# A change to a kernel

A Trainium2 kernel in raw Bass for eight cores. Each change is traced through the code before it is run; then its result is given, and at the end why.

## The inputs

The reference program's inputs, by name, type and shape, before any split over the cores:

~~~text
L0_attn_a_x: float32 [4, 512, 256]
L0_attn_a_qkv_w: float32 [16, 48]
L0_attn_a_conv_w0: float32 [8, 1, 3, 3]
L0_attn_a_conv_b0: float32 [8]
L0_attn_a_conv_w1: float32 [8, 1, 3, 3]
L0_attn_a_conv_b1: float32 [8]
L0_attn_a_proj_w: float32 [16, 16]
L0_attn_a_proj_b: float32 [16]
L0_attn_a_ln_w: float32 [16]
L0_attn_a_ln_b: float32 [16]
L0_attn_b_w_qkv: float32 [768, 256]
L0_attn_b_b_qkv: float32 [768]
L0_ffn_gate_W_packed: int32 [2048, 128]
L0_ffn_gate_scales: float32 [2048, 8]
L0_ffn_up_W_packed: int32 [2048, 128]
L0_ffn_up_scales: float32 [2048, 8]
L0_ffn_down_W_packed: int32 [256, 1024]
L0_ffn_down_scales: float32 [256, 64]
~~~

## The kernel

This version passes the check below. Parts that the changes do not touch are left out, as marked.

~~~python
from collections import namedtuple
from contextlib import ExitStack
import numpy as np
import concourse.bass as bass
from concourse import mybir
P = 128
CORES = 8
PAIR = 2
ROWS, D = 512, 256
RT = ROWS // P
OWN = ROWS // PAIR
QT = OWN // P
GRP = 32
OGRP = GRP // PAIR
KT = D // P
CH = 16
HCH = CH // 2
WIN = 8
HALVES = D // (WIN * CH)
WG = RT * HALVES
BLK = WIN * HCH
F = 2048
NCH = F // P
QB = 32
NH, HD = 16, 16
HG = P // HD
OW = 2 * HD + 1
CHUNK = 6
PR = 3
EPS = 1e-5
ROOT_BITS, ROOT_LINE, ROOT_CUBE, ROOT_LAST = 0x5F202000, 1.6808161, 0.70257502, 0.375
NEG = -1e30
X_EXP = 11
W_EXP = 12
SPLIT_BITS = 15
I_EXP = -8
WB_EXP = 6
MAX_EXP = 8
MQK, MKQ = 2 * P, P // PAIR
C_ID = 0
C_MQK = C_ID + P
C_MKQ = C_MQK + MQK
C_COS = C_MKQ + MKQ
C_SIN = C_COS + ROWS
C_ALL = C_SIN + ROWS
QK_STRIP = {1: (0, 512), 0: (512, 256)}
KQ_STRIP = {3: (0, 64), 0: (64, 256), 1: (320, 192), 2: (512, 128)}
STRIPS = 640
PAD = MKQ
SIDE = PAD + STRIPS // 2
KEYS_OF = ({0: (0, P), 1: (1, 0)}, {0: (0, 2 * P), 1: (1, P), 2: (1, 2 * P), 3: (0, 0)})
PICKED = 4
MATRICES = ("gate", "up", "down")
QUARTERS = 4
PIECE = F // QUARTERS
PIECES = ((0, 0), (1, 0), (2, 0), (0, 1), (1, 1), (2, 1), (0, 2), (1, 2), (2, 2), (0, 3), (1, 3), (2, 3))
READY = {piece: n + 1 for n, piece in enumerate(PIECES)}
EARLY = 5
SIGNALS = """
# ... lines 60 to 73 left out
LASTING = """
x_taken x_rows_in attn_b_weights_in a_back0 a_back1 codes_in0 codes_in1 codes_in2 codes_decoded codes_widened weight_lo_ready x_out_stored
""".split() + [f"scales_in{n}" for n in range(len(PIECES))]
ROW_SIGNALS = "var_ready rstd_ready xn_ready xt_ready xt_evacuated xt_lo_ready dve_chain".split()
FEED_SIGNALS = ROW_SIGNALS + """
# ... lines 79 to 81 left out
def program(nc, x, x_rows, a_qkv_blocks, a_shifted_blocks, a_proj_blocks, a_taps, a_conv_bias, a_proj_w, a_rows,
# ... lines 83 to 86 left out
    ALU = mybir.AluOpType
    ACT = mybir.ActivationFunctionType
    AX = mybir.AxisListType
    ctx = ExitStack()
    with ctx:
        def sb(name, shape, dt=f32):
            return ctx.enter_context(nc.sbuf_tensor(name, shape, dt))
        s = {}
        for name in SIGNALS + LASTING:
            s[name] = ctx.enter_context(nc.semaphore(name))
        shared = s
        def signals_of(stage, names):
            own = {name: ctx.enter_context(nc.semaphore(f"{name}_{stage}")) for name in names}
            return {**shared, **own}
# ... lines 101 to 105 left out
        cos_t = con[:, C_COS:C_COS + ROWS]
        sin_t = con[:, C_SIN:C_SIN + ROWS]
# ... lines 108 to 122 left out
        wb_hi = sb("wb_hi", [P, KT, 5, NH * HD], f16)
        wb_lo = sb("wb_lo", [P, KT, 5, NH * HD], f16)
# ... lines 125 to 144 left out
        xh, xl = (row_memory[:, (6 + n) * ROWS:(7 + n) * ROWS].bitcast(f16).rearrange("p (k r) -> p k r", k=KT)
                  for n in range(2))
# ... lines 147 to 150 left out
        PRODUCTS = 2 * WG * WIN * WIN * HCH
        CODES_AT = PRODUCTS
        QKV_AT = CODES_AT + 3 * F + 3 * F // 4
        TEMPS_AT = QKV_AT + 2 * F
# ... lines 155 to 170 left out
        banks = ctx.enter_context(nc.psum_tensor("banks", [P, 8, 512], f32))
        def bank(i, n=1):
            return banks[:, i:i + n, :].rearrange("p a b -> p (a b)")
        def chain(eng, sem):
            count = [0]
            def link(ins):
                count[0] += 1
                ins.then_inc(sem, 1)
                eng.wait_ge(sem, count[0])
            return link
        def ln_gather(s, dve, link, tiles):
            for j in tiles:
                ins = nc.vector.bn_aggr(mv[:, j, :], stats[:, j, :])
            link(ins)
            here = slice(tiles[0], tiles[-1] + 1)
            nc.vector.tensor_scalar(veps[:, here], mv[:, here, 1], EPS, 2.0 ** (-2 * X_EXP), ALU.add, ALU.mult
                                    ).then_inc(s["var_ready"], 1)
        def end_stats(dve, link, n):
            for j in range(n * QT, (n + 1) * QT):
                dve.wait_ge(first_feed["f_done"], j + 1)
                ins = nc.vector.bn_stats(stats[:, j, :], X[:, j, :])
            link(ins)
            ln_gather(second_rows, dve, link, range(n * QT, (n + 1) * QT))
        def ln_root(s, pool, tiles, n=0):
            pool.wait_ge(s["var_ready"], n + 1)
            here = slice(tiles[0], tiles[-1] + 1)
            nc.gpsimd.tensor_tensor(rstd[:, here], veps[:, here], half_neg[:, here], ALU.pow).then_inc(s["rstd_ready"], 1)
        def ln_apply(s, dve, src, tiles, n=0):
            dve.wait_ge(s["rstd_ready"], n + 1)
            for j in tiles:
                nc.vector.tensor_scalar(xn[:, j, :], src[:, j, :], mv[:, j, 0:1], rstd[:, j:j + 1],
                                        ALU.subtract, ALU.mult).then_inc(s["xn_ready"], 1)
        def keep_clock(o, count):
            for _ in range(count):
                nc.tensor.matmul(o, w_hi[0][:, F - P:F], w_hi[0][:, F - ROWS:F], start=True, stop=True)
        def turned_bank(n, kt):
            return bank((6, 4)[n] + kt)
        def transpose_rows(s, pe, columns, tiles, n=0):
            for j in tiles:
                pe.wait_ge(s["xn_ready"], j + 1)
                for kt in range(KT):
                    ins = nc.tensor.transpose(turned_bank(n, kt)[:, j * P:(j + 1) * P], columns(xn[:, j, :], kt), ident)
            ins.then_inc(s["xt_ready"], 1)
# ... lines 214 to 233 left out
        R = 3
# ... lines 235 to 238 left out
        LAG = 2
# ... lines 240 to 258 left out
        def wb_piece(w, n):
            return w.rearrange("p k n -> p (k n)")[:, n * D * KT:(n + 1) * D * KT]
        wb_parts = [w[:].rearrange("p k w n -> p k (w n)") for w in (wb_hi, wb_lo)]
        def window_view(t, br, which=None):
            v = t[:, :, which, :] if which is not None else t.rearrange("p a b c -> p a (b c)")
            v = v.rearrange("p a (b c) -> p a b c", c=HCH)
            return v if br == 0 else v.rearrange("p a b c -> p b a c")
        def by_channel(br, g):
            if br:
                return tuple(qk_cols[:, w, g] for w in range(2))
            return tuple(qkv_rows[:, g, w, :].rearrange("p (c t) -> p c t", t=WIN) for w in range(2))
        def by_token(br, which):
            if br:
                return v_cols[:, :, which, :].rearrange("p a (t c) -> p t a c", c=HCH)
            return qkv_rows[:, :, 2 + which, :].rearrange("p g (t c) -> p g t c", c=HCH)
        SIGN_LOW, SIGN_HIGH = 0x08080808, -0x7F7F7F80
        SMALL = 0x1C1C1C1C
# ... lines 276 to 291 left out
        def widen_codes(act, n):
            act.wait_ge(s["codes_decoded"], n + 1)
            if n >= 2:
                act.wait_ge(s["weight_lo_ready"], n - 1)
            nc.scalar.activation(mag[n % 2][:], mag8[n % 2][:].bitcast(f8), ACT.Copy, scale=2.0 ** FLOAT8_EXP
                                 ).then_inc(s["codes_widened"], 1)
        def piece_of(w, n):
            m, c2 = PIECES[n]
            if m < 2:
                return w[m][:].rearrange("p (k f) -> p k f", k=KT)[:, :, c2 * PIECE:(c2 + 1) * PIECE]
            return w[m][:, 2 * c2 * PIECE:2 * (c2 + 1) * PIECE].rearrange("p (c e h) -> p e c h", e=2, h=D)
# ... lines 303 to 318 left out
        LATE_AT = dict(zip(range(2, NCH), range(EARLY, len(PIECES))))
        WB_AT, WB_PIECES = NCH - 6, 5
        HALVED = {0: (0, 1, 2, 3), 3: (1, 2, 3)}
        def halved_by(stage, n):
            return sum(len(HALVED.get(t, ())) for t in range(stage)) + HALVED[stage].index(n) + 1
        def halve(dve, stage):
            for n in HALVED[stage]:
                dve.wait_ge(s["a_product"], WG * stage + 2 * n + 2)
                lower, upper = (prod[stage % 2][:, x * HCH // 2:(x + 1) * HCH // 2, 2 * n:2 * n + 2].rearrange(
                    "p c g b -> p c (g b)") for x in range(2))
                nc.vector.tensor_tensor(lower, lower, upper, ALU.add).then_inc(s["a_halved"], 1)
# ... lines 330 to 349 left out
        def second_half(t, f, m):
            return t[BLK:].rearrange("p f (i a r) -> p f a i r", a=WIN, r=4)[:, f, 4 * m:4 * m + 4]
        def second_turned(f, m):
            return bank(6 + m)[BLK:].rearrange("p (a f i r) -> p f a i r", f=2, i=16, r=4)[:, f]
        def add_attention(dve, n):
            dve.wait_ge(s["x_rows_in"], 16)
            dve.wait_ge(s[f"a_back{n}"], 16 * QT)
            for j in range(n * QT, (n + 1) * QT):
                nc.vector.tensor_tensor(X[:, j], X[:, j], a_back[:, j], ALU.add).then_inc(s["x_taken"], 1)
        def prepare():
            def sync(sp):
                def load_scale(n):
                    m, c2 = PIECES[n]
                    cols = slice(c2 * PIECE, (c2 + 1) * PIECE)
                    sp.dma_start(scale[m][:, 2 * cols.start:2 * cols.stop],
                                 split_scales[m][:, 2 * cols.start:2 * cols.stop].unsqueeze(1).broadcast_to(
                                     [D // QB, QB // 2, 2 * PIECE])).then_inc(s[f"scales_in{n}"], 16)
                def attn_a(dst, src):
                    sp.dma_start(dst, src).then_inc(s["attn_a_weights_in"], 16)
                for j in range(RT):
                    sp.dma_start(X[:, j], x[0, j * P:(j + 1) * P]).then_inc(s[f"a_x_in{j}"], 16)
# ... lines 371 to 398 left out
                for j in range(RT):
                    dst = scratch[:, j * P * CH:(j + 1) * P * CH].rearrange("c (p w) -> p c w", w=CH)
                    sp.wait_ge(s["a_tok_ready"], j + 1)
                    sp.dma_start(dst, t4[:, j]).then_inc(s[f"a_stored{j // QT}"], 16)
                for o in range(PAIR):
                    sp.wait_ge(s[f"a_stored{o}"], 16 * QT)
                    for t in range(QT):
                        sp.dma_start(a_back[:, QT * o + t],
                                     back[t * CH // QT:(t + 1) * CH // QT, o * OGRP:(o + 1) * OGRP]
                                     ).then_inc(s[f"a_back{o}"], 16)
            def gpsimd(pool):
                nc.gpsimd.memset(half_neg[:], -0.5).then_inc(s["constants_set"], 1)
                nc.gpsimd.memset(zeros[:], 0.0).then_inc(s["constants_set"], 1)
                nc.gpsimd.memset(ones[:], 1.0).then_inc(s["constants_set"], 1)
                nc.gpsimd.memset(two_rows[:], 0.0).then_inc(s["constants_set"], 1)
                pool.wait_ge(s["constants_set"], 4)
                for n in (0, GRP):
                    nc.gpsimd.memset(two_rows[n:n + 1], 1.0).then_inc(s["constants_set"], 1)
                pool.wait_ge(s["constants_set"], 6)
                for n in range(2):
                    pool.wait_ge(s["a_var_ready"], n + 1)
                    here = slice(n * QT, (n + 1) * QT)
                    nc.gpsimd.tensor_tensor(a_rstd[:, here], a_veps[:, here], half_neg[:, here], ALU.pow
                                            ).then_inc(s["a_rstd_ready"], 1)
                pool.wait_ge(s["weight_lo_ready"], 1)
                pool.wait_ge(s["attn_a_weights_in"], 16 * 5)
                xt3 = xna[:].rearrange("p j (t c) -> p (j t) c", c=CH)
                nc.gpsimd.tensor_tensor(xt3, xt3, lb.unsqueeze(1).broadcast_to([P, RT * CH, CH]), ALU.add
                                        ).then_inc(s["a_xn_biased"], 1)
# ... lines 428 to 588 left out
            def vector(dve):
                link = chain(dve, s["dve_chain_a"])
                nc.vector.memset(w_hi[0][:, F - ROWS:F], 0.0).then_inc(s["clock_words_set"], 1)
                def taps_of(br, tap):
                    return conv[:, br, tap, :].unsqueeze(1).broadcast_to([P, WIN, HCH])
# ... lines 594 to 624 left out
                def scale_max_own():
                    dve.wait_ge(s["scale_max_turned"], 1)
                    link(nc.vector.tensor_reduce(smax_own[:], bank(3)[0:3, 0:P], AX.X, ALU.max))
                    nc.vector.tensor_scalar(smax_diag[:], ident[0:3, 0:3], smax_own[:, 0:1], None, ALU.mult
                                            ).then_inc(s["scale_max_spread"], 1)
                def take_projected():
                    dve.wait_ge(s["conv_bias_projected"], 1)
                    nc.vector.tensor_tensor(pb_, pb_, bank(5)[:, 0:CH], ALU.add).then_inc(s["conv_bias_taken"], 1)
                def centre_projection():
# ... lines 634 to 642 left out
                    for n, row in enumerate((pb_, pb_w[:])):
                        link(nc.vector.tensor_copy(bias_parts[:, n], row))
                        nc.vector.tensor_tensor(bias_parts[GRP:GRP + 1, n], row[GRP:GRP + 1], bias_parts[GRP:GRP + 1, n],
                                                ALU.subtract).then_inc(s["a_bias_ready"], 1)
                def scale_powers():
                    dve.wait_ge(s["scale_max_all"], 1)
                    nc.vector.tensor_scalar(gmax[:], bank(3)[:, P:P + 3], 1e-30, None, ALU.max
                                            ).then_inc(s["scale_max_taken"], 1)
                    dve.wait_ge(s["scale_max_taken"], 1)
                    link(nc.vector.tensor_scalar(pow2[:].bitcast(i32), gmax[:].bitcast(i32), 0x7F800000, None,
                                                 ALU.bitwise_and))
                    link(nc.vector.reciprocal(rpow2[:], pow2[:]))
                    link(nc.vector.tensor_scalar(rpow2[:], rpow2[:], 2.0 ** W_EXP, None, ALU.mult))
                def split():
                    high, low = (split_pair[:, :, x] for x in range(2))
                    link(nc.vector.tensor_tensor(raw_scales, raw_scales, rpow2[:].unsqueeze(2).broadcast_to([P, 3, P]),
                                                 ALU.mult))
                    link(nc.vector.tensor_scalar(split_part, raw_scales, 2.0 ** SPLIT_BITS + 1, None, ALU.mult))
                    link(nc.vector.tensor_tensor(low_f32, split_part, raw_scales, ALU.subtract))
                    link(nc.vector.tensor_tensor(high, split_part, low_f32, ALU.subtract))
                    nc.vector.tensor_tensor(low, raw_scales, high, ALU.subtract).then_inc(s["scales_split"], 1)
                def softmax(br):
                    s64 = score[br][:].rearrange("p g i j -> p (g i) j")
                    S = bank(br).rearrange("p (w j) -> p w j", j=WIN)
                    dve.wait_ge(s["a_summed"], 4 * (br + 1))
                    link(nc.vector.tensor_reduce(smx[br][:], S, AX.X, ALU.max))
                    nc.vector.tensor_tensor(s64, S, smx[br][:].unsqueeze(2).broadcast_to([P, WG * WIN, WIN]),
                                            ALU.subtract).then_inc(s["a_score_shifted"], 1)
                def probabilities(br):
                    s64 = score[br][:].rearrange("p g i j -> p (g i) j")
                    r = rsum[br][:].rearrange("p g i -> p (g i)")
                    dve.wait_ge(s["a_exp_ready"], br + 1)
                    link(nc.vector.tensor_reduce(r, s64, AX.X, ALU.add))
                    link(nc.vector.reciprocal(r, r))
                    nc.vector.tensor_tensor(s64, s64, r.unsqueeze(2).broadcast_to([P, WG * WIN, WIN]), ALU.mult
                                            ).then_inc(s["a_prob_ready"], 1)
                    dve.wait_ge(s["a_prob_ready"], br + 1)
# ... lines 680 to 703 left out
                TH = RT * CH // 2
                full = [P, TH, CH]
                def half_of(t, m):
                    return t[:, m * RT * D // 2:(m + 1) * RT * D // 2].rearrange("p (t c) -> p t c", c=CH)
# ... lines 708 to 751 left out
        def gate_bank(i):
            return bank((0, 1, 6)[i % 3])
        def up_bank(i):
            return bank((2, 3, 7)[i % 3])
        def feed_forward(last):
# ... lines 757 to 760 left out
            G = ROWS // rows
            NST = NCH // G
            per_bank = tiles // 2
            def down_tile(j):
                return bank(4 + j // per_bank)[:, j % per_bank * D:(j % per_bank + 1) * D]
            def sync(sp):
                if not last:
                    sp.wait_ge(s["a_summed"], 16)
                    sp.wait_ge(s["a_back1"], 16 * QT)
                    sp.dma_start(wb32, b_qkv_t.rearrange("(k p) w n -> p k (w n)", p=P)
                                 ).then_inc(s["b_weights_f32_in"], 16)
                if last:
                    sp.wait_ge(s["f_done"], tiles)
                    sp.dma_start(out.rearrange("(j p) w -> p j w", p=P), xn[:, 0:tiles]
                                 ).then_inc(s["x_out_stored"], 16)
                    sp.wait_ge(s["x_out_stored"], 16)
            def gpsimd(pool):
                for n, these in enumerate(parts):
                    ln_root(s, pool, these, n)
            def scalar(act):
# ... lines 781 to 783 left out
                for n, these in enumerate(parts):
                    act.wait_ge(s["xt_ready"], n + 1)
                    cols = slice(these[0] * P, (these[-1] + 1) * P)
                    for kt in range(KT):
                        nc.scalar.copy(xh[:, kt, cols], turned_bank(n, kt)[:, cols]).then_inc(s["xt_evacuated"], 1)
                def gelu(i):
                    act.wait_ge(s["gate_ready"], i + 1)
                    if i >= 2:
                        act.wait_ge(s["inter_ready"], i - 1)
                    nc.scalar.activation(gl[i % 2], gate_bank(i), ACT.Gelu_apprx_tanh, scale=c_ge[:, 0:1]
                                         ).then_inc(s["gelu_ready"], 1)
                def inter_hi(i):
                    act.wait_ge(s["inter_ready"], i + 1)
                    if i >= R:
                        act.wait_ge(s["down_used"], i - R + 1)
                    nc.scalar.copy(ih[i % R], inter[i % R]).then_inc(s["inter_hi_ready"], 1)
# ... lines 800 to 811 left out
            def tensor(pe):
# ... lines 813 to 818 left out
                def even_and_odd(r, kt):
                    return r.rearrange("p (m k) -> p k m", k=KT)[:, kt]
                transpose_rows(s, pe, even_and_odd, parts[0])
                keep_clock(bank(0), 1)
                def hidden(m, i, o, part=None):
                    cols = slice(0, rows) if part is None else slice(part[0] * P, (part[-1] + 1) * P)
                    for g in range(G):
# ... lines 826 to 882 left out
            def vector(dve):
                link = chain(dve, s["dve_chain"])
                def row_stats(these):
                    for j in these:
                        dve.wait_ge(s["x_taken"], j + 1)
                        ins = nc.vector.bn_stats(stats[:, j, :], X[:, j, :])
                    link(ins)
                def low_parts(n):
                    cols = slice(parts[n][0] * P, (parts[n][-1] + 1) * P)
                    for kt in range(KT):
                        dve.wait_ge(s["xt_evacuated"], KT * n + kt + 1)
                        nc.vector.tensor_tensor(xl[:, kt, cols], turned_bank(n, kt)[:, cols], xh[:, kt, cols],
                                                ALU.subtract).then_inc(s["xt_lo_ready"], 1)
                if last:
                    ln_gather(s, dve, link, parts[0])
# ... lines 898 to 914 left out
                def inter_lo(i):
                    dve.wait_ge(s["inter_hi_ready"], i + 1)
                    if i >= R:
                        dve.wait_ge(s["down_used"], i - R + 1)
                    nc.vector.tensor_tensor(il[i % R], inter[i % R], ih[i % R], ALU.subtract
                                            ).then_inc(s["inter_lo_ready"], 1)
# ... lines 921 to 941 left out
                def rows_end(j):
                    dve.wait_ge(s["down_finished"], j // per_bank + 1)
                    nc.vector.scalar_tensor_tensor((xn if last else X)[:, j], down_tile(j), c_dn[:, 0:1], X[:, j],
                                                   ALU.mult, ALU.add).then_inc(s["f_done"], 1)
# ... lines 946 to 954 left out
        va = part([P, RT, NH, OW + 1], f16)
        qf = part([P, 4, ROWS])
        rsin = part([P, 4, ROWS])
        rh = part([P, 4, ROWS], f16)
        rl = part([P, 4, ROWS], f16)
        def turn_bank(t, swap):
            if t == 3:
                return bank(5)[:, swap * OWN:(swap + 1) * OWN]
            return bank((0, 2, 6)[t] + swap)
        def turn_of(t):
            return t // 2, (0, 1, 1, 0)[t]
        def wide(which):
            return ROWS if which else OWN
        def by_core(v):
            return v.rearrange("p (o c k) -> p o c k", o=PAIR, k=OGRP)
        def in_order(v):
            return v.rearrange("p (c o k) -> p o c k", o=PAIR, k=OGRP)
        def own_rows(v):
            return v.rearrange("p (c o k) -> p o c k", o=PAIR, k=OGRP)[:, 0]
        vf = part([P, RT, NH, HD])
        pt = [part([P, 2, STRIPS // 2]) for _ in range(PR)]
        padded = part([P, 2 * PR, 2, SIDE], f16)
        ph_w, pl_w = ([padded[:, x * PR + n] for n in range(PR)] for x in range(2))
        ph, pl = ([w[:, :, PAD:] for w in ws] for ws in (ph_w, pl_w))
        nmax = sb("nmax", [P, NH * QT])
        mxh = sb("mxh", [2 * QT, 2, 2, P], f16)
        rec = sb("rec", [P, QT, CHUNK])
        osc = sb("osc", [P, QT, CHUNK, HD])
        ring = 2
        steps = NH + 2
        AHEAD = 5
        PAIRED = 4
        SHARED = 3
        halves = [range(QT), range(QT, RT)]
        PICK_ORDER = ((0, 0), (1, 0), (1, 1), (1, 2), (1, 3), (0, 2))
        def pick_bank(which, n):
            return bank(n) if which else bank(4 + n // 2)
        def max_bank(q):
            return bank(2) if q else bank(4)
        def score_base(n):
            return ring * (n % 2) if n < PAIRED else 0
        def out_bank(c):
            return bank((6, 7, 3)[c])[:, 0:QT * CHUNK * OW].rearrange("p (j n c) -> p j n c", j=QT, c=OW)
        def column_bank():
            return bank(4, 2)
        def attention_b():
            s = second_rows
            def sync(sp):
                sp.wait_ge(first_feed["down_finished"], 2)
                sp.dma_start(ks[64:67], ring_rows[0:3]).then_inc(s["b_max_row_in"], 16)
                sp.dma_start(qs[64:65], ring_rows[3:4, :, 0:OWN]).then_inc(s["b_max_row_in"], 16)
                def spill_out(t):
                    g, which = turn_of(t)
                    first = (PICKED, HG)[g]
                    rows = slice(HD * first % P, P)
                    for lo, src, ready in ((0, rh, "b_hi_ready"), (1, rl, "b_lo_ready")):
                        sp.wait_ge(s[ready], t + 1)
                        sp.dma_start(spill[which, first:HG * (g + 1), lo, :, 0:wide(which)],
                                     src[rows, t, 0:wide(which)]).then_inc(s[f"b_spilled{t}"], 16)
                def stack(t):
# ... lines 1015 to 1019 left out
                    dst = (qs, ks)[which]
                    sp.dma_start(dst[0:2 * HD, heads, :], both).then_inc(stacked, 16)
                    if which:
                        sp.dma_start(dst[2 * HD:4 * HD, heads, :], both).then_inc(stacked, 16)
                    else:
                        for c, lo in ((2, 1), (3, 0)):
# ... lines 1026 to 1032 left out
                def max_row(q):
                    max_in = s[f"b_max_in{q % 2}"]
                    if q >= 2:
                        sp.wait_ge(max_in, 32 * (q // 2))
                    for lo in range(2):
                        sp.wait_ge(s["b_max_lo"] if lo else s["b_max_hi"], q + 1)
                        sp.dma_start(qs[65 + lo:66 + lo, 2 * q:2 * q + 2, :].rearrange(
                            "o n (t r) -> o (n t) r", r=P), mxh[:, q % 2, lo, :]).then_inc(max_in, 16)
                spill_out(2)
                max_row(0)
                spill_out(3)
                stack(2)
                max_row(1)
                stack(3)
                for q in range(2, NH // 2):
                    max_row(q)
            def gpsimd(pool):
                for n in range(2):
                    ln_root(s, pool, halves[n], n)
                nc.gpsimd.memset(va[:, :, :, 2 * HD:2 * HD + 1], 1.0).then_inc(s["b_heads_set"], 1)
                nc.gpsimd.memset(padded[:, :, :, 0:PAD].rearrange("p n s c -> p (n s) c"), 0.0
                                 ).then_inc(s["b_pads_set"], 1)
                pool.wait_ge(s["b_heads_set"], 1)
                pool.wait_ge(s["b_pads_set"], 1)
                for t in range(4):
                    w = wide(turn_of(t)[1])
                    pool.wait_ge(s["b_hi_ready"], t + 1)
                    nc.gpsimd.tensor_tensor(rl[:, t, 0:w], qf[:, t, 0:w], rh[:, t, 0:w], ALU.subtract
                                            ).then_inc(s["b_lo_ready"], 1)
                for n in range(NH):
                    if n == 2:
                        pool.wait_ge(s["b_vhi_ready"], 1)
                        nc.gpsimd.tensor_tensor(va[:, :, :, HD:2 * HD], vf, va[:, :, :, 0:HD], ALU.subtract
                                                ).then_inc(s["b_vlo_ready"], 1)
                    pool.wait_ge(s["b_phi_ready"], n + 1)
                    if n >= PR:
                        pool.wait_ge(s["b_av_done"], n - PR + 1)
                    mine = slice(0, 1 if n >= NH - SHARED else 2)
                    nc.gpsimd.tensor_tensor(pl[n % PR][:, mine], pt[n % PR][:, mine], ph[n % PR][:, mine], ALU.subtract
                                            ).then_inc(s["b_plo_ready"], 1)
            def scalar(act):
# ... lines 1074 to 1079 left out
                def parts_hi(t):
                    w = wide(turn_of(t)[1])
                    act.wait_ge(s["b_rope_ready"], t + 1)
                    nc.scalar.copy(rh[:, t, 0:w], qf[:, t, 0:w]).then_inc(s["b_hi_ready"], 1)
                def max_hi(q):
                    act.wait_ge(s["b_max_t_ready"], q + 1)
                    if q >= 2:
                        act.wait_ge(s[f"b_max_in{q % 2}"], 32 * (q // 2))
                    nc.scalar.activation(mxh[:, q % 2, 0, :], max_bank(q)[0:2 * QT, 0:P], ACT.Copy,
                                         scale=2.0 ** -MAX_EXP).then_inc(s["b_max_hi"], 1)
                parts_hi(0)
                parts_hi(1)
                for k, (which, n) in enumerate(PICK_ORDER):
# ... lines 1093 to 1095 left out
                    dst = ks[0:4 * HD, n] if which else qs[0:4 * HD, n:n + 2].rearrange("p n r -> p (n r)")
                    nc.scalar.copy(dst, pick_bank(which, n)[0:4 * HD]).then_inc(s["b_picked_out"], 1)
                max_hi(0)
                parts_hi(3)
                def probabilities(n):
                    act.wait_ge(s["b_kq_ready"], n + 1)
                    if n >= PR:
                        act.wait_ge(s["b_plo_ready"], n - PR + 1)
                    nc.scalar.activation(pt[n % PR].rearrange("p s c -> p (s c)"), column_bank()[:, 0:STRIPS], ACT.Exp,
                                         scale=float(HD) ** -0.5).then_inc(s["b_exp_ready"], 1)
                def probabilities_hi(n):
                    act.wait_ge(s["b_exp_ready"], n + 1)
                    if n >= PR:
                        act.wait_ge(s["b_av_done"], n - PR + 1)
                    nc.scalar.copy(ph[n % PR], pt[n % PR]).then_inc(s["b_phi_ready"], 1)
# ... lines 1111 to 1115 left out
                act.wait_ge(s["b_v_out"], 1)
                act.wait_ge(s["b_heads_set"], 1)
                nc.scalar.copy(va[:, :, :, 0:HD], vf).then_inc(s["b_vhi_ready"], 1)
                for n in range(2, NH):
                    if n % 2 == 0 and n // 2 + 1 < NH // 2:
# ... lines 1121 to 1123 left out
            def tensor(pe):
                def by_half(r, kt):
                    return r[:, kt * P:(kt + 1) * P]
                keep_clock(bank(0), 4)
                transpose_rows(s, pe, by_half, halves[0])
                keep_clock(bank(0), 1)
                def three(o, left, right, half=None):
                    n = 0
                    for a, b_, ready in ((0, 0, "xt_evacuated"), (1, 0, None), (0, 1, "xt_lo_ready")):
                        for kt in range(KT):
                            if half is not None and ready:
                                pe.wait_ge(s[ready], KT * half + kt + 1)
                            ins = nc.tensor.matmul(o, left(a, kt), right(b_, kt),
                                                   start=n == 0, stop=n == 3 * KT - 1)
                            n += 1
                    return ins
                def project(t, swaps=(0, 1)):
                    g, which = turn_of(t)
                    for swap in swaps:
                        three(turn_bank(t, swap)[:, 0:wide(which)],
                              lambda a, kt: (wb_hi, wb_lo)[a][:, kt, 2 * which + swap, g * P:(g + 1) * P],
                              lambda a, kt: (xh, xl)[a][:, kt, :] if which else own_rows((xh, xl)[a][:, kt, :]),
                              half=t if t < 2 and swap == 0 else None).then_inc(s["b_qk_projected"], 1)
                project(0)
                transpose_rows(s, pe, by_half, halves[1], 1)
                project(1)
                project(2)
                def project_values(j):
                    three(bank(6 + j // 2)[:, (j % 2) * D:(j % 2 + 1) * D],
                          lambda a, kt: (xh, xl)[a][:, kt, j * P:(j + 1) * P],
                          lambda a, kt: (wb_hi, wb_lo)[a][:, kt, 4, :]).then_inc(s["b_v_ready"], 1)
                for k, (which, n) in enumerate(PICK_ORDER):
                    pe.wait_ge(s["b_rope_sum"], 4 if which and n >= 2 else 2)
                    w = wide(which)
                    for m in range(1 if which else 2):
                        for lo, (src, ready) in enumerate(((rh, "b_hi_ready"), (rl, "b_lo_ready"))):
                            pe.wait_ge(s[ready], 1 + which)
                            ins = nc.tensor.matmul(pick_bank(which, n)[0:4 * HD, m * w:(m + 1) * w],
                                                   picks[:, n + m, which, lo, :], src[:, which, 0:w],
                                                   start=lo == 0, stop=lo == 1)
                    ins.then_inc(s["b_picked"], 1)
                def row_scores(n):
                    if n < PICKED:
                        pe.wait_ge(s["b_picked_out"], (3, 5, 6, 6)[n])
                    if n == PICKED:
                        pe.wait_ge(s["b_stacked0"], 16 * 5)
                    if n == HG:
                        pe.wait_ge(s["b_stacked1"], 16 * 5)
                    S = bank(score_base(n), ring)
                    for k, (t, (o, w)) in enumerate(QK_STRIP.items()):
                        if n >= 2:
                            pe.wait_ge(s["b_max_taken"], QT * (n - 1 if n > PAIRED else n - 2) + k + 1)
                        nc.tensor.matmul(S[:, o:o + w], qs[0:65, n, t * P:(t + 1) * P], ks[0:65, n, 0:w],
                                         start=True, stop=False, skip_group_check=True)
                        nc.tensor.matmul(S[:, o + w - MQK:o + w], eye_bf, mask_qk,
                                         start=False, stop=True, skip_group_check=True
                                         ).then_inc(s["b_qk_ready"], 1)
                def max_turn(q):
                    pe.wait_ge(s["b_max_taken"], 2 * QT * (q + 1))
                    if q >= 2:
                        pe.wait_ge(s["b_max_lo"], q)
                    nc.tensor.transpose(max_bank(q)[0:2 * QT, 0:P],
                                        nmax[:, 2 * QT * q:2 * QT * (q + 1)], ident
                                        ).then_inc(s["b_max_t_ready"], 1)
                def column_scores(n):
                    if n:
                        pe.wait_ge(s["b_exp_ready"], n)
                    S = column_bank()
# ... lines 1192 to 1200 left out
                def values(n):
                    if n == 0:
                        pe.wait_ge(s["b_v_out"], 1)
                        pe.wait_ge(s["b_vlo_ready"], 1)
                        pe.wait_ge(s["b_pads_set"], 1)
                    pe.wait_ge(s["b_plo_ready"], n + 1)
                    if n >= NH - SHARED:
                        pe.wait_ge(s["b_plo_shared"], n - (NH - SHARED) + 1)
                    for j in range(QT):
                        o = out_bank(n // CHUNK)[:, j, n % CHUNK]
                        for t, (side, at) in KEYS_OF[j].items():
                            for x, part_ in enumerate((ph_w, pl_w)):
                                ins = nc.tensor.matmul(o, part_[n % PR][:, side, at:at + P], va[:, t, n, 0:OW],
                                                       start=t == 0 and x == 0,
                                                       stop=t == len(KEYS_OF[j]) - 1 and x == 1)
                    ins.then_inc(s["b_av_done"], 1)
                pe.wait_ge(s["b_max_row_in"], 32)
                row_scores(0)
                row_scores(1)
                pe.wait_ge(s["b_picked_out"], len(PICK_ORDER))
                project(3)
                max_turn(0)
                row_scores(2)
                row_scores(3)
                pe.wait_ge(s["b_rope_sum"], 6)
                project_values(0)
                project_values(1)
                row_scores(4)
                pe.wait_ge(s["b_rope_sum"], 8)
                column_scores(0)
                project_values(2)
                max_turn(1)
                column_scores(1)
                row_scores(5)
                project_values(3)
                row_scores(6)
                keep_clock(bank(3), 3)
                max_turn(2)
                keep_clock(bank(3), 4)
                column_scores(2)
# ... lines 1241 to 1256 left out
            def vector(dve):
                link = chain(dve, s["dve_chain"])
                def low_parts(n):
                    for kt in range(KT):
                        dve.wait_ge(s["xt_evacuated"], KT * n + kt + 1)
                        nc.vector.tensor_tensor(in_order(xl[:, kt, :])[:, n], by_core(turned_bank(n, kt))[:, n],
                                                in_order(xh[:, kt, :])[:, n], ALU.subtract
                                                ).then_inc(s["xt_lo_ready"], 1)
                ln_apply(s, dve, X, halves[0], 0)
                end_stats(dve, link, 1)
                low_parts(0)
                ln_apply(s, dve, X, halves[1], 1)
                low_parts(1)
                dve.wait_ge(s["tables_in"], 16)
                def rope_sums(t):
                    g, which = turn_of(t)
                    w = wide(which)
                    for swap, (dst, table) in enumerate(((qf, cos_t), (rsin, sin_t))):
                        dve.wait_ge(s["b_qk_projected"], 2 * t + swap + 1)
                        o, src, tab = dst[:, t, 0:w], turn_bank(t, swap)[:, 0:w], table
                        if not which:
                            tab = own_rows(table)
                            o, src = (v.rearrange("p (c k) -> p c k", k=OGRP) for v in (o, src))
                        nc.vector.scalar_tensor_tensor(o, src, bqk[:, which, swap, g:g + 1], tab,
                                                       ALU.add, ALU.mult).then_inc(s["b_rope_sum"], 1)
                def rope_add(t):
                    w = wide(turn_of(t)[1])
                    dve.wait_ge(s["b_rope_sum"], 2 * t + 2)
                    nc.vector.tensor_tensor(qf[:, t, 0:w], qf[:, t, 0:w], rsin[:, t, 0:w], ALU.add
                                            ).then_inc(s["b_rope_ready"], 1)
                def values_out(tiles):
                    for j in tiles:
                        dve.wait_ge(s["b_v_ready"], 2 * (j // 2) + 2)
                        ins = nc.vector.scalar_tensor_tensor(
                            vf[:, j],
                            bank(6 + j // 2)[:, (j % 2) * D:(j % 2 + 1) * D].rearrange(
                                "p (n c) -> p n c", c=HD), 2.0 ** -(X_EXP + WB_EXP), bv[:], ALU.mult, ALU.add)
                    if tiles[-1] == RT - 1:
                        ins.then_inc(s["b_v_out"], 1)
                for t in range(3):
                    rope_sums(t)
                    rope_add(t)
                def maxima(n):
                    for k, (t, (o, w)) in enumerate(QK_STRIP.items()):
                        dve.wait_ge(s["b_qk_ready"], QT * n + k + 1)
                        nc.vector.tensor_reduce(nmax[:, QT * n + t:QT * n + t + 1],
                                                bank(score_base(n), ring)[:, o:o + w], AX.X, ALU.max,
                                                negate=True).then_inc(s["b_max_taken"], 1)
                def max_lo(q):
                    dve.wait_ge(s["b_max_hi"], q + 1)
                    if q >= 2:
                        dve.wait_ge(s[f"b_max_in{q % 2}"], 32 * (q // 2))
                    nc.vector.scalar_tensor_tensor(mxh[:, q % 2, 1, :], max_bank(q)[0:2 * QT, 0:P], 2.0 ** -MAX_EXP,
                                                   mxh[:, q % 2, 0, :], ALU.mult, ALU.subtract
                                                   ).then_inc(s["b_max_lo"], 1)
                def rows_out(c):
                    size = min(CHUNK, NH - c * CHUNK)
                    dve.wait_ge(s["b_av_done"], c * CHUNK + size)
                    T = out_bank(c)[:, :, 0:size]
                    r, o = rec[:, :, 0:size], osc[:, :, 0:size]
                    link(nc.vector.reciprocal(r, T[:, :, :, 2 * HD]))
                    for j in range(QT):
                        ins = nc.vector.tensor_reduce(o[:, j], T[:, j, :, 0:2 * HD].rearrange(
                            "p n (x c) -> p n c x", x=2), AX.X, ALU.add)
                    link(ins)
                    link(nc.vector.tensor_tensor(o, o, r.unsqueeze(3).broadcast_to([P, QT, size, HD]), ALU.mult))
                    xo = X[:, 0:QT, c * CHUNK * HD:(c * CHUNK + size) * HD].rearrange("p j (n c) -> p j n c", c=HD)
                    link(nc.vector.tensor_tensor(xo, xo, o, ALU.add))
                maxima(0)
                maxima(1)
                dve.wait_ge(s["b_qk_projected"], 8)
                rope_sums(3)
                max_lo(0)
                rope_add(3)
                maxima(2)
                maxima(3)
                maxima(4)
                values_out(range(2))
                max_lo(1)
                maxima(5)
                values_out(range(2, RT))
                maxima(6)
                for n in range(2, NH - 2):
                    if n % 2 == 0:
                        max_lo(n // 2 + 1)
                    if n + AHEAD < NH:
                        maxima(n + AHEAD)
                rows_out(0)
                rows_out(1)
                for n in range(NH - SHARED, NH):
# ... lines 1347 to 1349 left out
                    nc.vector.tensor_tensor(pl[n % PR][:, mine], pt[n % PR][:, mine], ph[n % PR][:, mine],
                                            ALU.subtract).then_inc(s["b_plo_shared"], 1)
                rows_out(2)
                for j in range(QT):
# ... lines 1354 to 1358 left out
        with nc.Block() as block:
            @block.sync
            def _(sp):
                attention_1.sync(sp)
                feed_1.sync(sp)
                attention_2.sync(sp)
                feed_2.sync(sp)
            @block.gpsimd
            def _(pool):
                attention_1.gpsimd(pool)
                feed_1.gpsimd(pool)
                attention_2.gpsimd(pool)
                feed_2.gpsimd(pool)
            @block.scalar
            def _(act):
                attention_1.scalar(act)
                feed_1.scalar(act)
                attention_2.scalar(act)
                feed_2.scalar(act)
            @block.tensor
            def _(pe):
                attention_1.tensor(pe)
                feed_1.tensor(pe)
                attention_2.tensor(pe)
                feed_2.tensor(pe)
            @block.vector
            def _(dve):
                attention_1.vector(dve)
                feed_1.vector(dve)
                attention_2.vector(dve)
                feed_2.vector(dve)
def shape_constants(half):
    c = np.zeros((P, C_ALL), np.float32)
    i = np.arange(P)
# ... lines 1393 to 1407 left out
def head_picks():
    picks = np.zeros((P, PICKED, 2, 2, 4, HD), np.float16)
    d = np.arange(HD)
    for n in range(PICKED):
        for which, order in enumerate(((0, 1, 1, 0), (0, 1, 0, 1))):
            for c, lo in enumerate(order):
                picks[HD * n + d, n, which, lo, c, d] = 1
    return picks.reshape(P, -1)
def kernel(**inputs):
# ... lines 1417 to 1445 left out
    both = np.stack([bias[:, :, 0:2], np.roll(bias[:, :, 0:2], HD // 2, -1)])
# ... lines 1447 to 1451 left out
    def by_chunk(t):
        return t.T.reshape(-1, NCH // 2, P, 2).swapaxes(2, 3).reshape(-1, F)
    def by_pair(t, rows):
        return t.T.reshape(NCH // 2, rows, D).swapaxes(0, 1).reshape(rows, F)
    def low_bytes(t):
        t = np.ascontiguousarray(t)
        return np.ascontiguousarray(t.view(np.uint8).reshape(P, F, t.dtype.itemsize)[:, :, 0])
# ... lines 1459 to 1464 left out
    for core in range(CORES):
        b, half = divmod(core, PAIR)
# ... lines 1467 to 1474 left out
    aps = [nc.dram_tensor(f"in_{n}", v.shape, mybir.dt.from_np(v.dtype), kind="ExternalInput").ap()
           for n, v in per_core[0].items()]
    scratch = nc.dram_tensor("scratch", (CH, ROWS * CH), mybir.dt.float32, kind="Internal").ap()
    split_scales = nc.dram_tensor("split_scales", (3, D // QB, 2 * F), mybir.dt.float16, kind="Internal").ap()
    spill = nc.dram_tensor("spill", (2, NH, 2, HD, ROWS), mybir.dt.float16, kind="Internal").ap()
    out = nc.dram_tensor("out_dram", (OWN, D), mybir.dt.float32, kind="ExternalOutput").ap()
# ... lines 1481 to 1487 left out
~~~

## The check

Each version is built for the chip and then run in the instruction-level simulator with its race detector on. The run must end, and the outputs must be finite and agree with the reference within bounds. A version can fail by a data race, a semaphore race, a deadlock, NaN or inf, wrong values, a read of memory that it has not written, or a refusal by the build. The simulator fills memory that was never written with NaN and refuses most reads of bytes that still belong to an earlier tile. The race detector takes semaphore waits and drains, with what follows from them, as order. Queue order serves between TensorE's matmuls and transposes, except in the row-tile case below; on another engine it does not order a compute instruction's write after an earlier compute instruction's read, whatever the distance. It also counts as data races, when nothing orders them, two engines on one PSUM bank and 32-partition quadrant, reads included; two matmuls from different row tiles of one tiling mode into one bank and quadrant; and two Pool instructions in which different Q7 cores both read or both write the same 16 partitions, the cores being counted from each operand's start partition. A wait on an engine's compute instruction covers its earlier compute instructions. Most reads of SBUF or PSUM bytes last written under another tensor's name are refused, padding included.

## Change 1, to the kernel above

~~~diff
--- before.py
+++ after.py
@@ -992,7 +992,7 @@
         def max_bank(q):
             return bank(2) if q else bank(4)
         def score_base(n):
-            return ring * (n % 2) if n < PAIRED else 0
+            return (6, 0, 2)[n] if n < 3 else 0
         def out_bank(c):
             return bank((6, 7, 3)[c])[:, 0:QT * CHUNK * OW].rearrange("p (j n c) -> p j n c", j=QT, c=OW)
         def column_bank():
@@ -1049,12 +1049,13 @@
             def gpsimd(pool):
                 for n in range(2):
                     ln_root(s, pool, halves[n], n)
-                nc.gpsimd.memset(va[:, :, :, 2 * HD:2 * HD + 1], 1.0).then_inc(s["b_heads_set"], 1)
-                nc.gpsimd.memset(padded[:, :, :, 0:PAD].rearrange("p n s c -> p (n s) c"), 0.0
-                                 ).then_inc(s["b_pads_set"], 1)
-                pool.wait_ge(s["b_heads_set"], 1)
-                pool.wait_ge(s["b_pads_set"], 1)
-                for t in range(4):
+                for t in (0, 2, 3):
+                    if t == 2:
+                        nc.gpsimd.memset(va[:, :, :, 2 * HD:2 * HD + 1], 1.0).then_inc(s["b_heads_set"], 1)
+                        nc.gpsimd.memset(padded[:, :, :, 0:PAD].rearrange("p n s c -> p (n s) c"), 0.0
+                                         ).then_inc(s["b_pads_set"], 1)
+                        pool.wait_ge(s["b_heads_set"], 1)
+                        pool.wait_ge(s["b_pads_set"], 1)
                     w = wide(turn_of(t)[1])
                     pool.wait_ge(s["b_hi_ready"], t + 1)
                     nc.gpsimd.tensor_tensor(rl[:, t, 0:w], qf[:, t, 0:w], rh[:, t, 0:w], ALU.subtract
@@ -1143,16 +1144,25 @@
                         three(turn_bank(t, swap)[:, 0:wide(which)],
                               lambda a, kt: (wb_hi, wb_lo)[a][:, kt, 2 * which + swap, g * P:(g + 1) * P],
                               lambda a, kt: (xh, xl)[a][:, kt, :] if which else own_rows((xh, xl)[a][:, kt, :]),
-                              half=t if t < 2 and swap == 0 else None).then_inc(s["b_qk_projected"], 1)
+                              half=0 if t == swap == 0 else None).then_inc(s["b_qk_projected"], 1)
+                def project_keys(half):
+                    for swap in range(2):
+                        ins = three(in_order(turn_bank(1, swap))[:, half],
+                                    lambda a, kt: (wb_hi, wb_lo)[a][:, kt, 2 + swap, 0:P],
+                                    lambda a, kt: in_order((xh, xl)[a][:, kt, :])[:, half],
+                                    half=half if swap == 0 else None)
+                        if half:
+                            ins.then_inc(s["b_qk_projected"], 1)
                 project(0)
+                project_keys(0)
                 transpose_rows(s, pe, by_half, halves[1], 1)
-                project(1)
+                project_keys(1)
                 project(2)
                 def project_values(j):
                     three(bank(6 + j // 2)[:, (j % 2) * D:(j % 2 + 1) * D],
                           lambda a, kt: (xh, xl)[a][:, kt, j * P:(j + 1) * P],
                           lambda a, kt: (wb_hi, wb_lo)[a][:, kt, 4, :]).then_inc(s["b_v_ready"], 1)
-                for k, (which, n) in enumerate(PICK_ORDER):
+                def pick(which, n):
                     pe.wait_ge(s["b_rope_sum"], 4 if which and n >= 2 else 2)
                     w = wide(which)
                     for m in range(1 if which else 2):
@@ -1164,7 +1174,9 @@
                     ins.then_inc(s["b_picked"], 1)
                 def row_scores(n):
                     if n < PICKED:
-                        pe.wait_ge(s["b_picked_out"], (3, 5, 6, 6)[n])
+                        pe.wait_ge(s["b_picked_out"], (2, 3, 6, 6)[n])
+                    if n == 0:
+                        pe.wait_ge(s["b_rope_sum"], 6)
                     if n == PICKED:
                         pe.wait_ge(s["b_stacked0"], 16 * 5)
                     if n == HG:
@@ -1172,7 +1184,7 @@
                     S = bank(score_base(n), ring)
                     for k, (t, (o, w)) in enumerate(QK_STRIP.items()):
                         if n >= 2:
-                            pe.wait_ge(s["b_max_taken"], QT * (n - 1 if n > PAIRED else n - 2) + k + 1)
+                            pe.wait_ge(s["b_max_taken"], QT * (n - 1 if n >= PAIRED else n - 2) + k + 1)
                         nc.tensor.matmul(S[:, o:o + w], qs[0:65, n, t * P:(t + 1) * P], ks[0:65, n, 0:w],
                                          start=True, stop=False, skip_group_check=True)
                         nc.tensor.matmul(S[:, o + w - MQK:o + w], eye_bf, mask_qk,
@@ -1214,12 +1226,16 @@
                                                        start=t == 0 and x == 0,
                                                        stop=t == len(KEYS_OF[j]) - 1 and x == 1)
                     ins.then_inc(s["b_av_done"], 1)
+                for which, n in PICK_ORDER[0:4]:
+                    pick(which, n)
                 pe.wait_ge(s["b_max_row_in"], 32)
                 row_scores(0)
+                for which, n in PICK_ORDER[4:]:
+                    pick(which, n)
                 row_scores(1)
+                max_turn(0)
                 pe.wait_ge(s["b_picked_out"], len(PICK_ORDER))
                 project(3)
-                max_turn(0)
                 row_scores(2)
                 row_scores(3)
                 pe.wait_ge(s["b_rope_sum"], 6)
@@ -1266,12 +1282,12 @@
                 end_stats(dve, link, 1)
                 low_parts(0)
                 ln_apply(s, dve, X, halves[1], 1)
-                low_parts(1)
                 dve.wait_ge(s["tables_in"], 16)
-                def rope_sums(t):
+                def rope_sums(t, swaps=(0, 1)):
                     g, which = turn_of(t)
                     w = wide(which)
-                    for swap, (dst, table) in enumerate(((qf, cos_t), (rsin, sin_t))):
+                    for swap in swaps:
+                        dst, table = ((qf, cos_t), (rsin, sin_t))[swap]
                         dve.wait_ge(s["b_qk_projected"], 2 * t + swap + 1)
                         o, src, tab = dst[:, t, 0:w], turn_bank(t, swap)[:, 0:w], table
                         if not which:
@@ -1293,9 +1309,17 @@
                                 "p (n c) -> p n c", c=HD), 2.0 ** -(X_EXP + WB_EXP), bv[:], ALU.mult, ALU.add)
                     if tiles[-1] == RT - 1:
                         ins.then_inc(s["b_v_out"], 1)
-                for t in range(3):
-                    rope_sums(t)
-                    rope_add(t)
+                rope_sums(0)
+                rope_add(0)
+                low_parts(1)
+                rope_sums(1)
+                rope_add(1)
+                rope_sums(2, (0,))
+                dve.wait_ge(s["b_hi_ready"], 2)
+                dve.wait_ge(s["b_lo_ready"], 1)
+                nc.vector.tensor_tensor(rl[:, 1], qf[:, 1], rh[:, 1], ALU.subtract).then_inc(s["b_lo_ready"], 1)
+                rope_sums(2, (1,))
+                rope_add(2)
                 def maxima(n):
                     for k, (t, (o, w)) in enumerate(QK_STRIP.items()):
                         dve.wait_ge(s["b_qk_ready"], QT * n + k + 1)
@@ -1324,9 +1348,9 @@
                     link(nc.vector.tensor_tensor(xo, xo, o, ALU.add))
                 maxima(0)
                 maxima(1)
+                max_lo(0)
                 dve.wait_ge(s["b_qk_projected"], 8)
                 rope_sums(3)
-                max_lo(0)
                 rope_add(3)
                 maxima(2)
                 maxima(3)
~~~

### Trace

1. Hunks in order.
 - `score_base`: heads 0, 1, 2 get banks 6-7, 0-1, 2-3, and later heads get 0-1.
 - Pool: `t` runs over 0, 2, 3, and the `va` and `padded` memsets move behind t=0.
 - PE: `project(1)` becomes `project_keys(0)` and `project_keys(1)`, on banks 2 and 3 through strided columns.
 - PE: the picks become `pick`, and the `row_scores` waits on `b_picked_out`, `b_rope_sum` and `b_max_taken` change.
 - PE: four picks, scores 0, two picks, scores 1, `max_turn(0)`, then `project(3)`.
 - DVE: `low_parts(1)` moves behind `rope_add(0)`, `rl[:, 1]` is computed on DVE, and `max_lo(0)` moves before `rope_sums(3)`.

2. Does the split key projection give the same 512 columns? `in_order` views a bank as c=16, o=2, k=16, so each half writes 16 runs of 16 fp32. The rhs uses the same view, so every column keeps its place. The weights index is `2 + swap, 0:P`, which is the old `2 * which + swap` at t=1, g=0. The second half's `start=True` clears written-bits over the whole bank. The Trainium skill's PSUM page says that only bits are cleared and the data stay. The first group has ended and nothing accumulates on it again, so its columns survive.

3. Are the inputs ready? `project(0)` waits for `xt_evacuated` and `xt_lo_ready` 1 and 2, which is all of half 0, and `project_keys(0)` reads only half 0. Half 1 waits at swap 0 for 3 and 4 of both. `project(2)` has no waits but follows on the same PE queue. `b_qk_projected` is raised only in half 1, so it still reads 1-2, 3-4, 5-6, 7-8. Banks 2 and 3 held `up_bank` results read by DVE before `low_parts(0)`, so the `xt_lo_ready` wait covers those reads.

4. Can the DVE reorder deadlock? `rope_sums(0)` needs only `project(0)`. `low_parts(1)` needs the half-1 transposes, which PE issues after `project_keys(0)`; those need `ln_apply(..., halves[1], 1)`, which is ahead of `rope_sums(0)` on DVE. No cycle. The ACT evacuation lines are left out; `parts_hi(0)` is printed after them.

5. Pick (0,0) writes bank 4, which `low_parts(1)` reads. Its wait `b_rope_sum` 2 no longer covers that read, since `rope_sums(0)` now precedes `low_parts(1)`. Is the bank open to a conflict? PE passed `xt_lo_ready` 3 and 4 in `project_keys(1)` before any pick, and the ACT reads passed `xt_evacuated` 4. Bank 5 for pick (0,2) closes the same way.

6. `rope_sums(0)` now writes `qf[:, 0]` and `rsin[:, 0]` before the half-1 transposes are known to have finished reading `xn`. The body of `part` and the place of `xn` are left out, so no overlap can be formed from printed lines. `xh` and `xl` were still being read by `project(1)` after these writes in the old order, so those do not share bytes with them.

7. `rl[:, 1]` on DVE: `qf[:, 1]` comes from `rope_add(1)` on the same engine, whose pipeline alone is no fence. The wait `b_hi_ready` 2 comes from `parts_hi(1)`, which waited `b_rope_ready` 2, so both inputs are complete. All three operands are SBUF, start at partition 0 and are 512 wide.

8. Is `b_lo_ready`, with two incrementing engines, a semaphore race? Pool t=0 gives 1. DVE waits for 1 and gives 2. Pool t=2 waits `b_hi_ready` 3, from ACT on `b_rope_ready` 3, from `rope_add(2)`, which follows the `rl` instruction on DVE. A wait on that engine covers its earlier instructions, so 3 comes after 2, and t=3 gives 4. The picks' waits 1 and 2 and the spill's 3 and 4 each mean one chain. Where ACT runs `parts_hi(2)` is left out; its input needs nothing past `rope_add(2)`.

9. Pool memsets: `va` is guarded by `b_heads_set` in ACT and `padded` by `b_pads_set` in `values(0)`. Both are still set once, and t=0 needs neither. The two waits after the memsets moved with them.

10. Score banks. Head 0 writes 6-7: `b_rope_sum` 6 closes `rope_sums(2)`, and `b_picked_out` 2 gives q heads 0-1 and k head 0. Head 1 writes 0-1: `b_picked_out` 3 means picks (1,0) and (1,1) are evacuated and k head 1 exists. Head 2 writes 2-3, where picks (1,2) and (1,3) are out at 6. Head 3 reuses head 1's banks: the wait is 2·1+k+1 = 3, 4, exactly the counts of `maxima(1)`. Head 4 waits 7, 8, the counts of `maxima(3)`; head 5 waits 9, 10; head 15 waits 29, 30, head 14's counts. The change to `n >= PAIRED` is needed and right.

11. Other users of those banks. `project_values(0)` takes bank 6 after `max_turn(0)` waited `b_max_taken` 4, past `maxima(0)`; bank 7 follows. `max_turn(1)` in bank 2 waits 8, past `maxima(2)`'s 6. `keep_clock(bank(3))` comes later still.

12. `max_turn(0)` uses bank 4, whose pick was evacuated at `b_picked_out` 1, and PE had waited 3. ACT's `max_hi(0)` follows all six pick copies, and all six picks are issued before scores 1. DVE's `max_lo(0)` waits `b_max_hi` 1 and then `b_qk_projected` 8 from `project(3)`, which waits for `b_picked_out` 6 and clears bank 5. No wait points back to `rope_sums(3)`. `column_scores(0)` overwrites banks 4-5 after `b_rope_sum` 8, which now follows `max_lo(0)` on DVE, so that read is covered; the rest of its body is left out.

13. Sync: `spill_out(2)` needs `b_lo_ready` 3, then `max_row(0)` needs `b_max_hi` and `b_max_lo` 1, then `spill_out(3)`. PE reaches `row_scores(4)`, with its `b_stacked0` wait, after `project(3)`, so the stacks have their inputs. The omitted part of `stack` is not changed.

14. Weighing: no printed line yields a fault. The riskiest new access is pick (0,0) on bank 4 against the delayed `low_parts(1)`, closed by the half-1 `xt_lo_ready` waits in `project_keys(1)`. The mixed increments on `b_lo_ready` are closed by the `rope_add(2)` chain. What remains is the unseen memory behind `part`. The forecast is that the version passes.

Verdict before the run: it passes the check (chance of passing: 85 in 100).

### Result

The version passed the check. It also gave the right result on a Trainium2 chip.

## Why change 1 passed

A near version failed with a data race:

~~~text
PsumBankConflict: PSUM bank conflict (core 0): DVE READ(banks) and the earlier PE WRITE(banks) both use PSUM bank 5, partitions 0-31, and nothing orders them: the earlier instruction is PE instruction #750 and engine DVE is only synchronized with PE instructions through #744.
Prior Instruction I-1555 :  PE Matmult out=[dt.float32@banks_set+2816:[[4096, 128], [1, 256]]] in=[dt.float16@row_memory_set+7680:[[8192, 128], [32, 16], [1, 16]], dt.float16@wb_hi_set+1664:[[2560, 128], [1, 128]]] start_tensor_calc=False stop_tensor_calc=True tile_size=(128, 128) tile_position=(0, 0)  update:S[b_qk_projected]++1
[cut]
~~~

From that version to this one:

~~~diff
--- before.py
+++ after.py
@@ -1350,4 +1350,5 @@
                 maxima(1)
                 max_lo(0)
+                dve.wait_ge(s["b_qk_projected"], 8)
                 rope_sums(3)
                 rope_add(3)
~~~

One place that is easy to break is bank 5. `turn_bank(3, swap)` returns `bank(5)[:, swap * OWN:(swap + 1) * OWN]`, so the two halves of `project(3)` share one bank on all partitions. The wait inside `rope_sums(3)` for swap 0 is `2 * t + swap + 1` = 7, which covers only the swap 0 matmuls, while PE goes on to write swap 1. The line that keeps it right is `dve.wait_ge(s["b_qk_projected"], 8)` before `rope_sums(3)`, with both swaps finished.

The near version lacks that line. Its message names a PE write at `banks_set+2816` = 5·512 + 256, the swap 1 half. The operand `wb_hi_set+1664` = 1280 + 256 + 128 is kt 1, index 1, g 1. DVE is synchronized through #744 and the write is #750: six matmuls, one swap's `3 * KT`. The part of the message shown does not name the DVE instruction. Since #744 is the last swap 0 matmul, the reader had passed the wait for 7 and not yet the one for 8, and on DVE that is the swap 0 read in `rope_sums(3)`.

The rule comes from the check: two engines on one PSUM bank and quadrant conflict, whatever the columns; the Trainium skill's PSUM page agrees for trn2. In the kernel before the change the same line stood before `rope_sums(3)`. The change moved `max_lo(0)` ahead of it, and that wait needs only `project(3)`, so no cycle is printed.

The trace in hindsight. The forecast was right. Step 12 came nearest: it quoted the wait for `b_qk_projected` 8 but used it only against a deadlock, and did not say that both swaps of `project(3)` share bank 5. Step 14 named pick (0,0) on bank 4 as the riskiest access; that risk is real and closed, but it is not the one the near version shows. Step 3 on the earlier users of banks 2 and 3, step 6 on the place of `xn`, and the ACT order in steps 4 and 8 rested on left-out lines. The pass settles them for the checker in this version; the chip gave the right result in its run.

To carry over. When DVE or PE work around a PSUM read is reordered, check whether the tile being read shares its bank with a later matmul group, and that either the reader waits for the last group in that bank, not just for its own columns, or PE waits for the read before it issues the later group.
